# A change to a kernel

A Trainium2 kernel in raw Bass. Each change is traced through the code before it is run; then its result is given, and at the end why.

## The inputs

From the reference program:

~~~python
kernel_name = 'mk_audio_tower_d2_tok_aud1d768_r4_7265b9'
~~~

The reference program's inputs, by name, type and shape:

~~~text
x: float32 [64, 4000]
L0_tok_mel_filters: float32 [40, 51]
L0_tok_dct: float32 [13, 40]
L0_tok_w_proj: float32 [13, 192]
L0_tok_b_proj: float32 [192]
L0_attn_w_qkv: float32 [576, 192]
L0_ffn_w_in: float32 [1024, 192]
L0_ffn_g_in: float32 [192]
L0_ffn_w_out: float32 [192, 512]
L0_ffn_g_out: float32 [512]
L1_attn_w_qkv: float32 [192, 2304]
L1_attn_w_out: float32 [768, 192]
L1_attn_b_out: float32 [192]
L1_ffn_ln_w: float32 [192]
L1_ffn_w_router: float32 [192, 16]
L1_ffn_wi: float32 [16, 192, 768]
L1_ffn_wo: float32 [16, 768, 192]
~~~

## The kernel

This version passes the check below. Parts that the changes do not touch are left out, as marked.

~~~python
import concourse.bass as bass
from concourse import mybir
from contextlib import ExitStack
F32, BF16, I32 = mybir.dt.float32, mybir.dt.bfloat16, mybir.dt.int32
U32 = mybir.dt.uint32
ALU = mybir.AluOpType
ACT = mybir.ActivationFunctionType
AX = mybir.AxisListType
CLIPS, SAMPLES, FRAME, HOP = 64, 4000, 100, 160
SEQ, DIM = 25, 192
TOKENS = CLIPS * SEQ
ROWS = 5 * SEQ
NT = -(-TOKENS // ROWS)
# ... lines 14 to 25 left out
RES, GATE = 256, 448
# ... lines 27 to 46 left out
    def put(name, value, rows=128):
# ... lines 48 to 73 left out
def at_least(eng, sem, n):
    if not (isinstance(n, int) and n <= 0):
        eng.wait_ge(sem, n)
def capped(n, top=NT):
    return min(n, top) if isinstance(n, int) else n
def pipeline(eng, stages, tiles):
    top = max(lag for _, lag in stages)
    def step(s):
        for stage, lag in stages:
            if not isinstance(s, int) or 0 <= s - lag < tiles:
                stage(s - lag)
    for s in range(top + 1):
        step(s)
    with eng.Fori(top + 1, tiles) as s:
        step(s)
    for s in range(tiles, tiles + top):
        step(s)
# ... lines 91 to 94 left out
def build(nc, x, consts, melT, dct, w_proj, b_proj, w_qkv0, w_in, g_in, w_out0, g_out,
          w_qkv1, w_out1, b_out, ln_w, w_router, experts, out, rows_dram):
    ctx = ExitStack()
    with ctx:
# ... lines 99 to 101 left out
        def sem(name):
            if name not in sems:
                sems[name] = ctx.enter_context(nc.semaphore(name))
            return sems[name]
# ... lines 106 to 108 left out
        def C(name, rows=128):
# ... lines 110 to 134 left out
            def take(n, dt=F32, rows=128):
                words = n if dt is not BF16 else -(-n // 2)
                a = big[0:rows, at[0]:at[0] + words]
                at[0] += words
                assert at[0] <= 8 * PAIR
                return a if dt is F32 else a.bitcast(dt)[:, 0:n]
            return take, at
        EARLY = 6 * PAIR
        take, early_end = carve(0)
        qkv = take(NT * 3 * DIM, rows=ROWS).rearrange("p (t n) -> p t n", t=NT)
        scores0 = take(NT * WIDE, BF16, ROWS).rearrange("p (t n) -> p t n", t=NT)
        v16 = take(NT * DIM, BF16, ROWS).rearrange("p (t n) -> p t n", t=NT)
        nv16 = take(NT * DIM, BF16, ROWS).rearrange("p (t n) -> p t n", t=NT)
        above = [take(WIDE // 2, BF16, ROWS) for _ in range(2)]
        below = [take(WIDE // 2, BF16, ROWS) for _ in range(2)]
        melT_sb = take(MELS, rows=2 * BINS)
        dct_sb = take(MELS, rows=MFCC)
        wproj_sb = take(DIM, rows=MFCC)
        w_emb = take(DIM, rows=MELS)
        wq0 = take(2 * 3 * DIM, rows=KC).rearrange("p (c n) -> p c n", c=2)
        frame = take(FRAME, rows=ROWS)
        frameT = take(ROWS, rows=FRAME)
        power = take(ROWS, rows=2 * BINS)
        logmel = take(ROWS, rows=MELS)
        hn = take(DIM, rows=ROWS)
        hnT = take(2 * ROWS, rows=KC).rearrange("p (c n) -> p c n", c=2)
        assert early_end[0] <= EARLY, early_end[0]
        take, _ = carve(EARLY)
        win_raw = take(2 * 2 * HID0, rows=KC).rearrange("p (c n) -> p c n", c=2)
        wout_raw = take(4 * DIM).rearrange("p (c n) -> p c n", c=4)
        l1sum = take(NT * 3 * HEADS, rows=ROWS).rearrange("p (t n) -> p t n", t=NT)
        l1inv = take(NT * 3 * HEADS, rows=ROWS)
        l1ratio = take(NT * 3 * HEADS, rows=ROWS)
        l1unit = take(NT * 3 * HEADS, rows=ROWS)
        unit = take(3 * DIM, rows=ROWS)
        whole = take(3 * DIM, rows=ROWS)
        qk_pad = take(2 * HEADS * 32, BF16, ROWS)
        qkT0 = take(6 * ROWS, BF16)
        junk16 = take(WIDE, BF16, ROWS)
        abs0 = take(NT, rows=ROWS)
        take, _ = carve(EARLY)
        xq = take(DIM, BF16, ROWS)
        xz = take(DIM, rows=ROWS)
        xqT = take(2 * ROWS, BF16, KC)
        egate = take(HID0, rows=ROWS)
        ug = take(HID0, rows=ROWS)
# ... lines 181 to 187 stand in the diff
        probs = take(WIDE, rows=ROWS)
        probsT = take(WIDE, rows=ROWS)
        outT = take(6 * ROWS)
        nT = take(2 * ROWS, rows=KC)
        row = sb("row", [ROWS, ROWLEN])
        h3 = row[:, RES:RES + DIM]
        heads_mem = sb("heads_mem", [128, NT * 128])
        prod = heads_mem[0:ROWS, 0:INNER]
        dev = heads_mem[0:ROWS, INNER:2 * INNER]
        mean64 = sb("mean64", [ROWS, D1])
        var64 = sb("var64", [ROWS, D1])
        ivar64 = sb("ivar64", [ROWS, D1])
        logv = sb("logv", [ROWS, D1])
        stats6 = sb("stats6", [ROWS, 6])
        rowmax, nmax, rsum, factor = (sb(n, [ROWS, HEADS]) for n in ("rowmax", "nmax", "rsum", "factor"))
        def reuse_of(mem, size):
            spot = [0]
            def take(n, dt=F32, rows=128):
                words = n if dt is not BF16 else -(-n // 2)
                a = mem[0:rows, spot[0]:spot[0] + words]
                spot[0] += words
                assert spot[0] <= size
                return a if dt is F32 else a.bitcast(dt)[:, 0:n]
            return take
        reuse = reuse_of(w1_mem, 6 * INNER)
        slot_rows = [reuse(ROWLEN) for _ in range(4)]
        rowsT = [reuse(2 * SLOTS) for _ in range(2)]
        hid = reuse(FF)
        hidT = reuse(FF)
        y_out = [reuse(DIM) for _ in range(2)]
        token_at = reuse(NT * NS, rows=ROWS).rearrange("p (t s) -> p t s", t=NT)
        reuse = reuse_of(wo1[:, :, :].rearrange("p c n -> p (c n)"), 6 * DIM)
        onehot16 = reuse(NT * EXPERTS, BF16, ROWS)
        hot = reuse(NT * EXPERTS, rows=ROWS).rearrange("p (t e) -> p t e", t=NT)
        where = reuse(NT * EXPERTS, rows=ROWS).rearrange("p (t e) -> p t e", t=NT)
        cmp13 = reuse(EXPERTS * NT).rearrange("p (e k) -> p e k", e=EXPERTS)
        cmp16 = reuse(EXPERTS * EXPERTS).rearrange("p (a b) -> p a b", a=EXPERTS)
        lane_hot = heads_mem[0:ROWS, :].rearrange("p (t l) -> p t l", t=NT)
        cmp28 = sb("cmp28", [128, NS, EXPERTS])[:, :, :]
        best, pos, lane_f, tile_f = (sb(n, [ROWS, NT])[:, :] for n in ("best", "pos", "lane_f", "tile_f"))
        pos_i, lane_i, tile_i = (sb(n, [ROWS, NT], I32)[:, :] for n in ("pos_i", "lane_i", "tile_i"))
        cnt, ntile, base, base128, ends = (sb(n, [128, EXPERTS])[:, :]
                                           for n in ("cnt", "ntile", "base", "base128", "ends"))
        expert, odd, pair2, own_f, both_f = (
            sb(n, [128, NS])[:, :] for n in ("expert", "odd", "pair2", "own_f", "both_f"))
        mine = sb("mine", [128, NS + 4])
# ... lines 234 to 271 left out
        def _(sp):
# ... lines 273 to 306 left out
            pipeline(sp, [(store_row, 0)], NT)
# ... lines 308 to 312 left out
        def _(pe):
# ... lines 314 to 361 left out
            pipeline(pe, [(frame_turn, 0), (mel, 1), (hn_turn, 2),
# ... lines 363 to 391 left out
            pipeline(pe, [(qk_turn, 0), (scores0_mm, 1)], NT)
# ... lines 393 to 411 left out
            pipeline(pe, [(pv0(0), 0), (pv0(1), 0)], NT)
            pe.wait_ge(sem("h1"), 2 * NT)
            pe.wait_ge(sem("in_attn1"), 48)
            def x2_turn(t):
                pe.wait_ge(sem("x2"), t + 1)
                at_least(pe, sem("logits"), t - 3)
                for c in range(2):
                    mm = pe.transpose(bank[1][0:KC, c * ROWS:(c + 1) * ROWS],
                                      x2[:, c * KC:(c + 1) * KC], ident[0:ROWS, 0:ROWS])
                mm.then_inc(sem("x2_turned"), 1)
            def qk1(t):
# ... lines 423 to 431 left out
            def xq_turn(t):
# ... lines 433 to 457 left out
            def probs_turn(t):
# ... lines 459 to 465 left out
            def project1(t):
                pe.wait_ge(sem("outT"), t + 1)
                at_least(pe, sem("h3"), t)
# ... lines 469 to 482 left out
            def normed_turn(t):
# ... lines 484 to 494 left out
                    for c in range(2):
                        mm = pe.matmul(bank[3 + half][0:ROWS, 0:384], x2T[:, c, :],
                                       w1[:, c, 2 * INNER + half * 384:2 * INNER + (half + 1) * 384],
                                       start=(c == 0), stop=(c == 1))
                mm.then_inc(sem("v1_mm"), 1)
            def router_mm(t):
                pe.wait_ge(sem("nT"), t + 1)
                for c in range(2):
                    mm = pe.matmul(bank[1][0:ROWS, 0:EXPERTS], nT[:, c * ROWS:(c + 1) * ROWS],
                                   router[:, c, :], start=(c == 0), stop=(c == 1))
                mm.then_inc(sem("router_mm"), 1)
            def yq_turn(t):
                pe.wait_ge(sem("yq"), t + 1)
                pe.wait_ge(sem("xqT"), t + 1)
                for c in range(4):
                    mm = pe.transpose(bank16[0][:, c * PITCH16:c * PITCH16 + ROWS],
                                      yq[:, c * 128:(c + 1) * 128], ident16[0:ROWS, 0:ROWS])
                mm.then_inc(sem("yq_turned"), 1)
            def scores1(t):
                at_least(pe, sem("probsT"), 3 * t)
                pe.wait_ge(sem("qkT1"), 3 * (t + 1))
                for b in range(3):
                    mm = pe.matmul(bank[5 + b][0:ROWS, 0:4 * ROWS], ident16[0:ROWS, 0:ROWS],
                                   other16[:, :].unsqueeze(1).to_broadcast([ROWS, 4, ROWS]),
                                   start=True, stop=False)
                mm.then_inc(sem("mask_mm"), 1)
                pe.wait_ge(sem("mask_mm"), t + 1)
                def one(n):
                    head = ORDER1[n]
                    p, j = 64 * (head % 2), head // 2
                    return pe.matmul(bank[5 + n // 4][0:ROWS, (n % 4) * ROWS:(n % 4 + 1) * ROWS],
                                     qkT1[p:p + 64, j * ROWS:(j + 1) * ROWS],
                                     qkT1[p:p + 64, (6 + j) * ROWS:(7 + j) * ROWS],
                                     start=False, stop=(n % 4 == 3))
                one(8)
                one(9).then_inc(sem("even_heads"), 1)
                for n in range(8):
                    mm = one(n)
                    if n % 4 == 3:
                        mm.then_inc(sem("scores1_mm"), 1)
                pe.wait_ge(sem("even_heads"), t + 1)
                one(10)
                one(11).then_inc(sem("scores1_mm"), 1)
            def ffn_out(t):
                pe.wait_ge(sem("yqT"), t + 1)
                for c in range(4):
# ... lines 541 to 547 stand in the diff
            rank = bank[2][0:ROWS, 0:NT * EXPERTS]
            real = [ROWS] * (NT - 1) + [LAST]
            hot16 = lambda i, n=ROWS: onehot16[0:n, i * EXPERTS:(i + 1) * EXPERTS]
            for i in range(NT):
                o = rank[:, i * EXPERTS:(i + 1) * EXPERTS]
                pe.matmul(o, tri16[0:real[i], 0:ROWS], hot16(i, real[i]), start=True, stop=(i == 0))
                for before in range(i):
                    pe.matmul(o, ones16[0:ROWS, 0:ROWS], hot16(before), start=False,
                              stop=(before == i - 1))
            for i in range(NT):
                mm = pe.matmul(bank[3][:, 0:EXPERTS], ones16[0:real[i], :],
                               onehot16[0:real[i], i * EXPERTS:(i + 1) * EXPERTS],
                               start=(i == 0), stop=(i == NT - 1))
            mm.then_inc(sem("rank_mm"), 1)
            pe.wait_ge(sem("lanes"), 1)
            for i in range(NT):
                mm = pe.matmul(bank[4][:, 0:NS], lane_hot[0:real[i], i, :], token_at[0:real[i], i, :],
                               start=(i == 0), stop=(i == NT - 1))
            mm.then_inc(sem("slots_mm"), 1)
            pe.wait_ge(sem("picks"), 1)
            pe.wait_ge(sem("in_experts"), 8 * 16)
            def rows_turn(s, p):
                pe.wait_ge(sem(f"rows_in{p}"), 4 * (s - p) + 16)
                at_least(pe, sem("rowsT"), 2 * s)
                for c in range(2):
                    mm = pe.transpose(bank[0][:, c * SLOTS:(c + 1) * SLOTS],
                                      slot_rows[p][:, c * 128:(c + 1) * 128], ident)
                mm.then_inc(sem("rows_turned"), 1)
            def expert_in(s, p):
                own = pe.value_load(picks[0:1, bass.ds(s, 1)], min_val=0, max_val=7 * PAIR + BLOCK)
                both = pe.value_load(picks[0:1, bass.ds(s + NS + 1, 1)], min_val=0,
                                     max_val=7 * PAIR + 2 * BLOCK)
                pe.wait_ge(sem("rowsT"), 2 * (s + 1))
                at_least(pe, sem("hid"), 2 * s)
                for half in range(2):
                    pe.matmul(bank[1 + half][:, 0:384], rowsT[p % 2][:, 0:SLOTS],
                              big[:, bass.ds(own + half * 384, 384)], start=True, stop=False)
                    mm = pe.matmul(bank[1 + half][:, 0:384], rowsT[p % 2][:, SLOTS:2 * SLOTS],
                                   big[:, bass.ds(both + half * 384, 384)], start=False, stop=True)
                    mm.then_inc(sem("expert_in_mm"), 1)
            def hid_turn(s, p):
                pe.wait_ge(sem("hid"), 2 * (s + 1))
                at_least(pe, sem("hidT"), 2 * s)
                for c in range(6):
                    mm = pe.transpose(bank[3 + c // 3][:, (c % 3) * SLOTS:(c % 3 + 1) * SLOTS],
                                      hid[:, c * 128:(c + 1) * 128], ident)
# ... lines 594 to 606 left out
        def _(act):
# ... lines 608 to 639 left out
            pipeline(act, [(frame_copy, 0), (log, 1), (hnT_copy, 2), (square, 0), (qkv_copy, 2)], NT)
# ... lines 641 to 650 left out
            pipeline(act, [(qkT0_copy, 0), (abs_sum, 1)], NT)
            def x2T_copy(t):
                act.wait_ge(sem("x2_turned"), t + 1)
# ... lines 654 to 656 left out
            def log_var(t):
# ... lines 658 to 671 left out
            def outT_copy(t):
# ... lines 673 to 676 left out
            def gate_sigmoid(t):
# ... lines 678 to 681 left out
                link(act.activation(egate, bank[4][0:ROWS, :], ACT.Exp, scale=small[0:ROWS, 12:13]))
                act.activation(yz, bank[3][0:ROWS, :], ACT.Copy, scale=small[0:ROWS, 13:14])\
                    .then_inc(sem("up"), 1)
                link(act.activation(egate, egate, ACT.Ln, bias=C("ones", ROWS)[:, 0:1]))
                act.activation(egate, egate, ACT.Exp, scale=-1.0).then_inc(sem("egate"), 1)
            def y_square(t):
                act.wait_ge(sem("y"), t + 1)
                act.activation(egate, ug, ACT.Square, accum_out=small[0:ROWS, 41:42])\
                    .then_inc(sem("ysum"), 1)
            def probsT_copy(t):
                at_least(act, sem("pv1_mm"), t)
                for b in range(3):
                    act.wait_ge(sem("probs_turned"), 3 * t + b + 1)
                    copy(probsT[:, b * 500:(b + 1) * 500], bank[5 + b][0:ROWS, 0:500])\
                        .then_inc(sem("probsT"), 1)
            def nT_copy(t):
                act.wait_ge(sem("normed_turned"), t + 1)
                at_least(act, sem("router_mm"), t)
                copy(nT, bank[1][0:KC, 0:2 * ROWS]).then_inc(sem("nT"), 1)
            def vx_copy(t):
                act.wait_ge(sem("v1_mm"), t + 1)
                at_least(act, sem("pv1_mm"), t)
                for half in range(2):
                    ins = copy(vx[:, half * 6:half * 6 + 6, 0:D1],
                               bank[3 + half][0:ROWS, 0:384].rearrange("p (h d) -> p h d", d=D1))
                ins.then_inc(sem("vx"), 1)
            def dev_square(t):
                act.wait_ge(sem("dev"), t + 1)
                act.activation(dev, dev, ACT.Square).then_inc(sem("sq"), 1)
            def router_exp(t):
                act.wait_ge(sem("logits"), t + 1)
                act.activation(small[0:ROWS, 44:60], tile_of(logits, t), ACT.Exp,
                               bias=small[0:ROWS, 43:44], accum_out=small[0:ROWS, 42:43])\
                    .then_inc(sem("router_exp"), 1)
            def yqT_copy(t):
                act.wait_ge(sem("yq_turned"), t + 1)
                at_least(act, sem("ffn_out_mm"), t)
                copy(by_chunk(yqT), turned16(4)).then_inc(sem("yqT"), 1)
            def softmax_exp(t):
                at_least(act, sem("probs_turned"), 3 * t)
                for n in range(HEADS):
                    if n % 4 == 0:
                        act.wait_ge(sem("rowmax"), 3 * t + n // 4 + 1)
                    ins = act.activation(probs[:, n * ROWS:(n + 1) * ROWS],
                                         bank[5 + n // 4][0:ROWS, (n % 4) * ROWS:(n % 4 + 1) * ROWS],
                                         ACT.Exp, bias=nmax[:, n:n + 1], scale=D1 ** -0.5)
# ... lines 728 to 735 stand in the diff
                for half in range(2):
                    act.wait_ge(sem("expert_in_mm"), 2 * s + half + 1)
                    act.activation(hid[:, half * 384:(half + 1) * 384], bank[1 + half][:, 0:384],
                                   ACT.Relu).then_inc(sem("hid"), 1)
            slot_pipeline(act, [(hid_relu, 1)])
        @block.vector
        def _(v):
            v.wait_ge(sem("in_const"), 16)
            for dst, src in ((ident16, "ident"), (tri16, "tri"), (ones16, "ones")):
                v.tensor_copy(dst[:, :], C(src)).then_inc(sem("ident16"), 1)
            v.tensor_copy(same16[:, :], C("same", ROWS)).then_inc(sem("ident16"), 1)
            v.tensor_copy(other16[:, :], C("other", ROWS)).then_inc(sem("ident16"), 1)
            v.memset(qk_pad, 0.0).then_inc(sem("pads"), 1)
            v.wait_ge(sem("in_wq0"), 16)
            v.tensor_reduce(COLSUM[0:KC, 0:1], wq0, AX.XY, ALU.add, apply_absolute_value=True)\
                .then_inc(sem("colsum"), 1)
            v.wait_ge(sem("in_ffn"), 32)
            v.tensor_reduce(COLSUM[0:KC, 1:2], win_raw, AX.XY, ALU.add, apply_absolute_value=True)\
                .then_inc(sem("colsum"), 1)
            v.tensor_reduce(COLSUM[:, 2:3], wout_raw, AX.XY, ALU.add, apply_absolute_value=True)\
                .then_inc(sem("colsum"), 1)
            link = chain(v, "w_step")
            v.wait_ge(sem("wsum_mm"), 1)
            link(v.tensor_scalar(S_W, bank[6][:, 0:1], 1.0 / (3 * DIM * DIM), 1e-5, ALU.mult, ALU.add))
            link(v.reciprocal(R_W[:, 2:3], S_W))
            link(v.tensor_scalar(wq0, wq0, R_W[0:KC, 2:3], ROUND, ALU.mult, ALU.add))
            link(v.tensor_scalar(wq0, wq0, ROUND, 1.0, ALU.subtract, ALU.min))
            v.tensor_scalar(wq0, wq0, -1.0, None, ALU.max).then_inc(sem("wq0_ternary"), 1)
            v.wait_ge(sem("in_vec"), 80)
            mv = small[0:ROWS, 0:2]
            def statistics(link, src):
                hold(v)
                link(v.bn_stats(stats6[:, :], src))
                hold(v)
                link(v.bn_aggr(mv, stats6[:, :]))
            def rsqrt(name, t):
                v.wait_ge(sem(name + "_rsqrt"), t + 1)
            def embed_norm(t):
                link = chain(v, "embed_step", t, 2)
                v.wait_ge(sem("embed_mm"), t + 1)
                v.tensor_tensor(tile_of(h, t), bank[3][0:ROWS, 0:DIM], bprojb[:, :], ALU.add)\
                    .then_inc(sem("h0"), 1)
                v.wait_ge(sem("h0"), t + 1)
                at_least(v, sem("hn_turned"), t)
                statistics(link, tile_of(h, t))
                v.tensor_scalar(small[0:ROWS, 24:25], mv[:, 1:2], 1e-5, None, ALU.add)\
# ... lines 782 to 790 left out
            pipeline(v, [(embed_norm, 1), (l1_sums, 2)], NT)
# ... lines 792 to 832 left out
                                    bank[1 + r][0:ROWS, 0:375].rearrange("p (h n) -> p h n", h=3),
                                    same16[:, :].unsqueeze(1).to_broadcast([ROWS, 3, ROWS]),
                                    ALU.mult).then_inc(sem("scores0"), 1)
            v.wait_ge(sem("pads"), 1)
            pipeline(v, [(ternary, 0), (mask0, 1)], NT)
            v.wait_ge(sem("wsum_mm"), 2)
            link(v.tensor_scalar(S_IN, bank[7][:, 0:1], 1.0 / (2 * HID0 * DIM), 1e-5, ALU.mult, ALU.max))
            link(v.tensor_scalar(S_OUT, bank[7][:, 1:2], 1.0 / (HID0 * DIM), 1e-5, ALU.mult, ALU.max))
            link(v.reciprocal(R_W[:, 0:2], scal[:, 1:3]))
            link2 = chain(v, "w2_step")
            link2(v.tensor_scalar(win_raw, win_raw, R_W[0:KC, 0:1], ROUND, ALU.mult, ALU.add))
            link2(v.tensor_scalar(win_raw, win_raw, ROUND, 1.0, ALU.subtract, ALU.min))
            v.tensor_scalar(win16[:, :, :], win_raw, -1.0, None, ALU.max).then_inc(sem("win_ternary"), 1)
            link2(v.tensor_scalar(wout_raw, wout_raw, R_W[:, 1:2], ROUND, ALU.mult, ALU.add))
            link2(v.tensor_scalar(wout_raw, wout_raw, ROUND, 1.0, ALU.subtract, ALU.min))
            v.tensor_scalar(wout16[:, :, :], wout_raw, -1.0, None, ALU.max).then_inc(sem("win_ternary"), 1)
            v.wait_ge(sem("abs0_mm"), 1)
            link2(v.tensor_reduce(INT_SUM, bank[5][:, 0:NT], AX.X, ALU.add))
            link2(v.scalar_tensor_tensor(GAIN, S_QKV[:, 0:1], D0 ** -0.5, S_QKV[:, 1:2], ALU.mult, ALU.mult))
            link2(v.tensor_tensor(S_A, INT_SUM, GAIN, ALU.mult))
            link2(v.tensor_scalar(S_A, S_A, 1.0 / (CLIPS * HEADS * SEQ * SEQ), 1e-5, ALU.mult, ALU.add))
            link2(v.reciprocal(IGAIN, GAIN))
            link2(v.scalar_tensor_tensor(T_HI, S_A, 0.5, IGAIN, ALU.mult, ALU.mult))
            link2(v.tensor_scalar(T_LO, T_HI, -1.0, None, ALU.mult))
            link2(v.tensor_tensor(FAC0, S_A, S_QKV[:, 2:3], ALU.mult))
            def thresholds(half):
                def stage(t):
                    at_least(v, sem("pv0_mm"), 2 * t - 1 + half)
                    s = tile_of(scores0, t)[:, half * WIDE // 2:(half + 1) * WIDE // 2]
                    v.tensor_scalar(above[half], s, T_HI[0:ROWS, :], None, ALU.is_gt)
                    v.tensor_scalar(below[half], s, T_LO[0:ROWS, :], None, ALU.is_lt)\
                        .then_inc(sem("above_below"), 1)
                return stage
            def add_attn0(half):
                def stage(t):
                    v.wait_ge(sem("pv0_mm"), 2 * t + half + 1)
                    heads = lambda a: a.rearrange("p (b n) -> p b n", b=3)[:, :, 32 * half:32 * half + 32]
                    v.scalar_tensor_tensor(heads(tile_of(h, t)), heads(bank[6 * half][0:ROWS, 0:DIM]),
                                           FAC0[0:ROWS, :], heads(tile_of(h, t)),
                                           ALU.mult, ALU.add).then_inc(sem("h1"), 1)
                return stage
            pipeline(v, [(thresholds(0), 0), (add_attn0(0), 1), (thresholds(1), 0),
                         (add_attn0(1), 1)], NT)
            v.memset(vx[:, :, D1:D1 + 1], 1.0).then_inc(sem("vx_ones"), 1)
            def quantise(t):
                link = chain(v, "quant_step", t, 7)
# ... lines 879 to 885 stand in the diff
                link(v.scalar_tensor_tensor(xz, x, s(0), ginb[:, :], ALU.subtract, ALU.mult))
                link(v.tensor_reduce(s(5), xz, AX.X, ALU.max, apply_absolute_value=True))
                rsqrt("quant", t)
                link(v.tensor_tensor(s(7), s(5), s(27), ALU.mult))
                link(v.tensor_scalar(s(8), s(7), 1e-5, 1.0 / 127, ALU.max, ALU.mult))
                link(v.reciprocal(s(9), s(8)))
                link2 = chain(v, "quant_step2", t, 5)
                link2(v.tensor_tensor(s(10), s(27), s(9), ALU.mult))
                link2(v.tensor_tensor(s(11), s(8), S_IN[0:ROWS, :], ALU.mult))
                link2(v.tensor_tensor(s(13), s(11), s(11), ALU.mult))
                link2(v.tensor_scalar(s(12), s(11), -1.0, None, ALU.mult))
                link2(v.tensor_scalar(xz, xz, s(10), ROUND, ALU.mult, ALU.add))
                at_least(v, sem("xq_turned"), t)
                v.tensor_scalar(xq, xz, ROUND, None, ALU.subtract).then_inc(sem("xq"), 1)
            def silu(t):
                s = lambda a: small[0:ROWS, a:a + 1]
                link = chain(v, "y_step", t, 1)
                v.wait_ge(sem("up"), t + 1)
                v.tensor_tensor(ug, bank[4][0:ROWS, :], yz, ALU.mult).then_inc(sem("hidden_read"), 1)
                v.wait_ge(sem("hidden_read"), t + 1)
                v.wait_ge(sem("egate"), t + 1)
                v.tensor_tensor(ug, ug, egate, ALU.mult).then_inc(sem("y"), 1)
                v.wait_ge(sem("y"), t + 1)
                link(v.tensor_tensor(yz, ug, goutb[:, :], ALU.mult))
                v.wait_ge(sem("ysum"), t + 1)
                v.tensor_scalar(s(28), s(41), 1.0 / HID0, 1e-6, ALU.mult, ALU.add)\
                    .then_inc(sem("y_var"), 1)
                v.tensor_reduce(s(14), yz, AX.X, ALU.max, apply_absolute_value=True)\
                    .then_inc(sem("ymax"), 1)
            def quantise_y(t):
                s = lambda a: small[0:ROWS, a:a + 1]
                link = chain(v, "y_step2", t, 6)
                v.wait_ge(sem("ymax"), t + 1)
                rsqrt("y", t)
                link(v.tensor_tensor(s(17), s(14), s(29), ALU.mult))
                link(v.tensor_scalar(s(18), s(17), 1e-5, 1.0 / 127, ALU.max, ALU.mult))
                link(v.reciprocal(s(19), s(18)))
                link(v.tensor_tensor(s(20), s(19), s(29), ALU.mult))
                link(v.tensor_scalar(yz, yz, s(20), ROUND, ALU.mult, ALU.add))
                at_least(v, sem("yq_turned"), t)
                v.tensor_scalar(yq, yz, ROUND, None, ALU.subtract).then_inc(sem("yq"), 1)
                link(v.tensor_tensor(s(21), s(18), S_OUT[0:ROWS, :], ALU.mult))
            def add_ffn_norm(t):
                link = chain(v, "x2_step", t, 2)
                v.wait_ge(sem("ffn_out_mm"), t + 1)
                v.scalar_tensor_tensor(tile_of(h, t), bank[0][0:ROWS, FFN_OUT:FFN_OUT + DIM], small[0:ROWS, 21:22],
                                       tile_of(h, t), ALU.mult, ALU.add).then_inc(sem("h2"), 1)
                v.wait_ge(sem("h2"), t + 1)
                at_least(v, sem("x2_turned"), t)
# ... lines 935 to 937 left out
                rsqrt("x2", t)
                v.tensor_scalar(x2, tile_of(h, t), mv[:, 0:1], small[0:ROWS, 31:32],
                                ALU.subtract, ALU.mult).then_inc(sem("x2"), 1)
            def row_max(t):
# ... lines 942 to 950 left out
            def product(t):
# ... lines 952 to 963 left out
            def mean_heads(t):
# ... lines 965 to 971 left out
            def variance(t):
# ... lines 973 to 977 left out
            def gate_heads(t):
                link = chain(v, "gate_step", t, 3)
                v.wait_ge(sem("scaled"), t + 1)
                link(v.tensor_reduce(factor[:, :], dev.rearrange("p (h d) -> p h d", h=HEADS),
                                     AX.X, ALU.add))
                v.wait_ge(sem("logvar"), t + 1)
                link(v.tensor_scalar(small[0:ROWS, 22:23], small[0:ROWS, 40:41], -1.0,
                                     -0.5 * D1 * LOG2PI, ALU.mult, ALU.add))
                link(v.tensor_scalar(factor[:, :], factor[:, :], 0.25 * (HEADS - 1),
                                     small[0:ROWS, 22:23], ALU.mult, ALU.add))
                v.tensor_tensor(prod.rearrange("p (h d) -> p h d", h=HEADS),
                                prod.rearrange("p (h d) -> p h d", h=HEADS),
                                factor[:, :].unsqueeze(2).to_broadcast([ROWS, HEADS, D1]),
                                ALU.mult).then_inc(sem("gated"), 1)
            def add_attn1_norm(t):
                link = chain(v, "h3_step", t, 5)
                v.wait_ge(sem("project1_mm"), t + 1)
                at_least(v, sem("row_stored"), 16 * t)
                v.tensor_tensor(h3, bank[2][0:ROWS, 0:DIM], tile_of(h, t), ALU.add)\
                    .then_inc(sem("h3"), 1)
                v.wait_ge(sem("h3"), t + 1)
                link(v.tensor_tensor(h3, h3, boutb[:, :], ALU.add))
                s = lambda a: small[0:ROWS, a:a + 1]
                x3 = tile_of(h, t)
                statistics(link, h3)
                link(v.tensor_scalar(s(33), s(1), 1 + 1e-6, 1e-11, ALU.mult, ALU.add))
                v.tensor_scalar(s(32), s(1), 1e-5, None, ALU.add).then_inc(sem("h3_var"), 1)
                rsqrt("h3", t)
                v.scalar_tensor_tensor(row[:, 0:DIM], h3, s(0), lnwb[:, :], ALU.subtract, ALU.mult)\
                    .then_inc(sem("h3_centred"), 1)
                link(v.tensor_scalar(x3, h3, s(0), s(34), ALU.subtract, ALU.mult))
                v.wait_ge(sem("h3_centred"), t + 1)
                v.tensor_scalar(row[:, 0:DIM], row[:, 0:DIM], s(35), None, ALU.mult)\
                    .then_inc(sem("normed"), 1)
                v.wait_ge(sem("normed"), t + 1)
                v.tensor_copy(row[:, DIM:DIM + 64], row[:, 128:DIM])
                v.tensor_tensor(h3, x3, h3, ALU.add).then_inc(sem("row_dup"), 1)
            def router_max(t):
                v.wait_ge(sem("router_mm"), t + 1)
                link = chain(v, "router_step", t, 2)
                lg = tile_of(logits, t)
                link(v.tensor_copy(lg, bank[1][0:ROWS, 0:EXPERTS]))
                hold(v)
                link(v.tensor_reduce(small[0:ROWS, 23:24], lg, AX.X, ALU.max))
                v.tensor_scalar(small[0:ROWS, 43:44], small[0:ROWS, 23:24], -1.0, None, ALU.mult)\
                    .then_inc(sem("logits"), 1)
            def router_prob(t):
                v.wait_ge(sem("router_exp"), t + 1)
                v.wait_ge(sem("row_dup"), t + 1)
# ... lines 1027 to 1035 stand in the diff
            lg = logits[:, :, :]
            link(v.tensor_reduce(best, lg, AX.X, ALU.max))
            link(v.tensor_tensor(hot, lg, best.unsqueeze(2).to_broadcast(grid), ALU.is_equal))
            link(v.tensor_tensor(hot, hot, C("rev", ROWS).unsqueeze(1).to_broadcast(grid), ALU.mult))
            link(v.tensor_reduce(best, hot, AX.X, ALU.max))
            link(v.tensor_tensor(hot, hot, best.unsqueeze(2).to_broadcast(grid), ALU.is_equal))
            v.tensor_copy(onehot16, hot.rearrange("p t e -> p (t e)")).then_inc(sem("onehot"), 1)
            v.wait_ge(sem("rank_mm"), 1)
            link(v.tensor_copy(cnt, bank[3][:, 0:EXPERTS]))
            link(v.tensor_tensor(cmp13, cnt.unsqueeze(2).to_broadcast([128, EXPERTS, NT]),
                                 C("count").unsqueeze(1).to_broadcast([128, EXPERTS, NT]), ALU.is_gt))
            link(v.tensor_reduce(ntile, cmp13, AX.X, ALU.add))
            link(v.tensor_tensor(cmp16, ntile.unsqueeze(1).to_broadcast([128, EXPERTS, EXPERTS]),
                                 C("below").rearrange("p (a b) -> p a b", a=EXPERTS), ALU.mult))
            link(v.tensor_reduce(base, cmp16, AX.X, ALU.add))
            link(v.tensor_scalar(base128, base, float(SLOTS), None, ALU.mult))
            link(v.tensor_tensor(where, bank[2][0:ROWS, 0:NT * EXPERTS]
                                 .rearrange("p (t e) -> p t e", e=EXPERTS),
                                 base128[0:ROWS, :].unsqueeze(1).to_broadcast(grid), ALU.add))
            link(v.tensor_tensor(where, where, hot, ALU.mult))
            link(v.tensor_reduce(pos, where, AX.X, ALU.add))
            link(v.tensor_copy(pos_i, pos))
            link(v.tensor_scalar(lane_i, pos_i, SLOTS - 1, None, ALU.bitwise_and))
            link(v.tensor_scalar(tile_i, pos_i, 7, None, ALU.logical_shift_right))
            link(v.tensor_copy(lane_f, lane_i))
            link(v.tensor_copy(tile_f, tile_i))
            link(v.tensor_tensor(lane_hot, C("lane", ROWS).unsqueeze(1).to_broadcast([ROWS, NT, 128]),
                                 lane_f.unsqueeze(2).to_broadcast([ROWS, NT, 128]), ALU.is_equal))
            link(v.tensor_tensor(token_at, C("slot", ROWS).unsqueeze(1).to_broadcast([ROWS, NT, NS]),
                                 tile_f.unsqueeze(2).to_broadcast([ROWS, NT, NS]), ALU.is_equal))
            v.tensor_tensor(token_at, token_at, C("token", ROWS).unsqueeze(2)
                            .to_broadcast([ROWS, NT, NS]), ALU.mult).then_inc(sem("lanes"), 1)
            link(v.tensor_tensor(ends, base, ntile, ALU.add))
            link(v.tensor_tensor(cmp28, ends.unsqueeze(1).to_broadcast([128, NS, EXPERTS]),
                                 C("slot").unsqueeze(2).to_broadcast([128, NS, EXPERTS]), ALU.is_le))
            link(v.tensor_reduce(expert, cmp28, AX.X, ALU.add))
            link(v.tensor_scalar(expert, expert, float(EXPERTS - 1), None, ALU.min))
            link(v.tensor_copy(expert_i, expert))
            link(v.tensor_scalar(odd_i, expert_i, 1, None, ALU.bitwise_and))
            link(v.tensor_copy(odd, odd_i))
            link(v.tensor_tensor(pair2, expert, odd, ALU.subtract))
            link(v.tensor_scalar(own_f, pair2, PAIR / 2.0, None, ALU.mult))
            link(v.tensor_scalar(both_f, own_f, float(2 * BLOCK), None, ALU.add))
            link(v.scalar_tensor_tensor(own_f, odd, float(BLOCK), own_f, ALU.mult, ALU.add))
            link(v.tensor_scalar(mine[:, 0:NS], odd, C("side"), None, ALU.is_equal))
            v.tensor_copy(picks[:, 0:NS], own_f)
            v.tensor_copy(picks[:, NS + 1:2 * NS + 1], both_f).then_inc(sem("picks"), 1)
            v.wait_ge(sem("slots_mm"), 1)
            link(v.tensor_copy(slot_f, bank[4][:, 0:NS]))
            link(v.tensor_scalar(empty, slot_f, 0.0, float(4 * TOKENS), ALU.is_equal, ALU.mult))
            link(v.scalar_tensor_tensor(slot_f, slot_f, -1.0, empty, ALU.add, ALU.add))
            for p in range(4):
                v.memset(slot_rows[p], 0.0).then_inc(sem("slots"), 1)
            v.tensor_copy(slot_i, slot_f).then_inc(sem("slots"), 1)
            def rowsT_copy(s, p):
                v.wait_ge(sem("rows_turned"), s + 1)
                at_least(v, sem("expert_in_mm"), 2 * (s - 1))
                v.tensor_copy(rowsT[p % 2][:, 0:SLOTS], bank[0][:, 0:SLOTS]).then_inc(sem("rowsT"), 1)
                m = mine[:, s:s + 1] if isinstance(s, int) else mine[:, bass.ds(s, 1)]
                v.tensor_scalar(rowsT[p % 2][:, SLOTS:2 * SLOTS], bank[0][:, SLOTS:2 * SLOTS], m, None,
                                ALU.mult).then_inc(sem("rowsT"), 1)
            def hidT_copy(s, p):
                at_least(v, sem("expert_out_mm"), s)
                for half in range(2):
                    v.wait_ge(sem("hid_turned"), 2 * s + half + 1)
                    v.tensor_copy(hidT[:, half * 384:(half + 1) * 384], bank[3 + half][:, 0:384])\
                        .then_inc(sem("hidT"), 1)
            def combine(s, p):
                v.wait_ge(sem("expert_out_mm"), s + 1)
                at_least(v, sem(f"y_stored{p % 2}"), 8 * (s - p % 2))
                r = slot_rows[p]
                v.scalar_tensor_tensor(y_out[p % 2], bank[5][:, 0:DIM], r[:, GATE:GATE + 1],
                                       r[:, RES:RES + DIM], ALU.mult, ALU.add)\
                    .then_inc(sem("y_slots"), 1)
            slot_pipeline(v, [(rowsT_copy, 0), (hidT_copy, 2), (combine, 2)])
        @block.gpsimd
        def _(g):
            def powers(name, a, n=1):
                def stage(t):
                    g.wait_ge(sem(name + "_var"), t + 1)
                    g.tensor_tensor(small[0:ROWS, a + n:a + 2 * n], small[0:ROWS, a:a + n],
                                    C("minus_half", ROWS)[:, 0:n], ALU.pow)\
                        .then_inc(sem(name + "_rsqrt"), 1)
                return stage
            g.wait_ge(sem("in_const"), 16)
            pipeline(g, [(powers("embed", 24), 0)], NT)
            prod3 = prod.rearrange("p (h d) -> p h d", h=HEADS)
            dev3 = dev.rearrange("p (h d) -> p h d", h=HEADS)
            def deviation(t):
                g.wait_ge(sem("mean"), t + 1)
                g.tensor_tensor(dev3, prod3, mean64[:, :].unsqueeze(1).to_broadcast([ROWS, HEADS, D1]),
                                ALU.subtract).then_inc(sem("dev"), 1)
            def scale_squares(t):
# ... lines 1129 to 1135 stand in the diff
            def gather(s):
                if s >= 4:
                    g.wait_ge(sem("y_slots"), s - 3)
                g.indirect_dma_start(slot_rows[s % 4], None, rows_dram,
                                     bass.IndirectOffsetOnAxis(ap=slot_i[:, s:s + 1], axis=0),
                                     bounds_check=TOKENS - 1, oob_is_err=False)\
                    .then_inc(sem(f"rows_in{s % 4}"), 16)
            for s in range(4):
                gather(s)
            for s in range(NS):
                if s + 4 < NS:
                    gather(s + 4)
                g.wait_ge(sem("y_slots"), s + 1)
                g.indirect_dma_start(out_rows, bass.IndirectOffsetOnAxis(ap=slot_i[:, s:s + 1], axis=0),
                                     y_out[s % 2], None,
                                     bounds_check=TOKENS - 1, oob_is_err=False)\
                    .then_inc(sem(f"y_stored{s % 2}"), 16)
            for p in range(2):
                g.wait_ge(sem(f"y_stored{p}"), 8 * NS)
        for name, n, steps in chains:
            assert not steps or n[0] == steps, (name, n[0], steps)
def kernel(**inputs):
    import numpy as np
    import concourse.bacc as bacc
    from concourse.bass_utils import run_bass_kernel_spmd
    nc = bacc.Bacc("TRN2", target_bir_lowering=False, num_devices=1)
    arrays, args = {}, []
    def give(name, a):
        a = np.ascontiguousarray(a)
        arrays[name] = a
        args.append(nc.dram_tensor(name, a.shape, mybir.dt.from_np(a.dtype), kind="ExternalInput").ap())
    def chunks(w, rows):
        return w.reshape(-1, rows, w.shape[1]).transpose(1, 0, 2)
    i = {k: np.asarray(v) for k, v in inputs.items()}
    give("in_x", i["x"])
    give("in_consts", constants())
    mel = i["L0_tok_mel_filters"].T
    give("in_melT", np.concatenate([mel, mel], 0))
    give("in_dct", i["L0_tok_dct"])
    give("in_w_proj", i["L0_tok_w_proj"])
    give("in_b_proj", i["L0_tok_b_proj"])
    give("in_w_qkv0", chunks(i["L0_attn_w_qkv"].T, KC))
    give("in_w_in", chunks(i["L0_ffn_w_in"].T, KC))
    give("in_g_in", i["L0_ffn_g_in"])
    give("in_w_out0", chunks(i["L0_ffn_w_out"].T, 128))
# ... lines 1181 to 1196 left out
~~~

## The check

Each version is built for the chip and then run in the instruction-level simulator with its race detector on. The run must end, and the outputs must be finite and agree with the reference within bounds. A version can fail by a data race, a semaphore race, a deadlock, NaN or inf, wrong values, a read of memory that it has not written, or a refusal by the build. The simulator fills memory that was never written with NaN and refuses most reads of bytes that still belong to an earlier tile.

## Change 1, to the kernel above

~~~diff
--- before.py
+++ after.py
@@ -181,7 +181,7 @@
         yz = take(HID0, rows=ROWS)
         yq = take(HID0, BF16, ROWS)
         yqT = take(4 * ROWS, BF16)
-        x2 = xz
+        x2 = take(DIM, rows=ROWS)
         x2T = take(2 * ROWS, rows=KC).rearrange("p (c n) -> p c n", c=2)
         qkT1 = take(12 * ROWS)
         vx = take(HEADS * (D1 + 1), rows=ROWS).rearrange("p (h d) -> p h d", h=HEADS)
@@ -541,7 +541,7 @@
                     mm = pe.matmul(bank[0][0:ROWS, FFN_OUT:FFN_OUT + DIM], yqT[:, c * ROWS:(c + 1) * ROWS],
                                    wout16[:, c, :], start=(c == 0), stop=(c == 3))
                 mm.then_inc(sem("ffn_out_mm"), 1)
-            pipeline(pe, [(x2_turn, 1), (qk1, 1), (normed_turn, 4), (xq_turn, 0), (probs_turn, 2),
+            pipeline(pe, [(x2_turn, 1), (qk1, 1), (xq_turn, 0), (probs_turn, 2), (normed_turn, 4),
                           (ffn_in, 0), (router_mm, 4), (scores1, 1), (gated_turn, 3),
                           (pv1, 2), (yq_turn, 0), (project1, 3), (ffn_out, 0), (v1, 1)], NT)
             pe.wait_ge(sem("onehot"), 1)
@@ -728,8 +728,8 @@
                 ins.then_inc(sem("probs"), 1)
             act.preload_act_table_set("natural_log_exp_and_others")
             pipeline(act, [(x2T_copy, 1), (dev_square, 3), (qkT1_copy, 1), (xqT_copy, 0),
-                           (nT_copy, 4), (probsT_copy, 2), (log_var, 3), (gate_sigmoid, 0),
-                           (router_exp, 4), (y_square, 0), (outT_copy, 3), (yqT_copy, 0),
+                           (log_var, 3), (probsT_copy, 2), (nT_copy, 4), (gate_sigmoid, 0),
+                           (y_square, 0), (router_exp, 4), (outT_copy, 3), (yqT_copy, 0),
                            (softmax_exp, 1), (vx_copy, 1)], NT)
             def hid_relu(s, p):
                 at_least(act, sem("hid_turned"), 2 * s)
@@ -879,7 +879,6 @@
                 s = lambda a: small[0:ROWS, a:a + 1]
                 v.wait_ge(sem("h1"), 2 * (t + 1))
                 x = tile_of(h, t)
-                at_least(v, sem("x2_turned"), t)
                 statistics(link, x)
                 v.tensor_scalar(s(26), s(1), 1 + 1e-6, 1e-11, ALU.mult, ALU.add)\
                     .then_inc(sem("quant_var"), 1)
@@ -1027,9 +1026,9 @@
                 v.reciprocal(row[:, GATE:GATE + 1], small[0:ROWS, 42:43]).then_inc(sem("row_ready"), 1)
             v.memset(row[:, :], 0.0).then_inc(sem("vx_ones"), 1)
             v.wait_ge(sem("vx_ones"), 2)
-            pipeline(v, [(add_attn1_norm, 4), (quantise, 0), (variance, 3), (gate_heads, 3),
-                         (router_max, 4), (silu, 0), (router_prob, 4), (quantise_y, 0),
-                         (row_max, 1), (product, 2), (add_ffn_norm, 0), (mean_heads, 2)], NT)
+            pipeline(v, [(quantise, 0), (variance, 3), (add_attn1_norm, 4), (gate_heads, 3),
+                         (silu, 0), (router_max, 4), (router_prob, 4), (quantise_y, 0),
+                         (product, 2), (row_max, 1), (add_ffn_norm, 0), (mean_heads, 2)], NT)
             link = chain(v, "route_step")
             v.wait_ge(sem("logits"), NT)
             grid = [ROWS, NT, EXPERTS]
@@ -1129,7 +1128,7 @@
                 g.wait_ge(sem("ivar"), t + 1)
                 g.tensor_tensor(dev3, dev3, ivar64[:, :].unsqueeze(1).to_broadcast([ROWS, HEADS, D1]),
                                 ALU.mult).then_inc(sem("scaled"), 1)
-            pipeline(g, [(powers("h3", 32, 2), 4), (powers("quant", 26), 0), (scale_squares, 3),
+            pipeline(g, [(powers("quant", 26), 0), (powers("h3", 32, 2), 4), (scale_squares, 3),
                          (powers("y", 28), 0), (powers("x2", 30), 0), (deviation, 2)], NT)
             g.wait_ge(sem("slots"), 5)
             g.wait_ge(sem("row_stored"), 16 * NT)
~~~

### Trace

1. Hunks in order.
 - `x2` becomes its own `take(DIM, rows=ROWS)`: 192 more words in the late carve of `big`, and every later take moves by 192.
 - PE pipeline: `normed_turn` (lag 4) goes behind `xq_turn` and `probs_turn`.
 - ACT pipeline: `log_var` and `probsT_copy` go ahead of `nT_copy`, and `y_square` ahead of `router_exp`.
 - `quantise` loses `at_least(v, sem("x2_turned"), t)`.
 - Vector pipeline: `add_attn1_norm` goes behind `quantise` and `variance`, `silu` ahead of `router_max`, and `product` ahead of `row_max`.
 - Pool pipeline: the "quant" power goes ahead of the "h3" power.

2. Space. The assert is `at[0] <= 8 * PAIR`, and this carve starts at `6 * PAIR`, so 2·PAIR words are available. ROWS = 125, DIM = 192, HEADS = 12, D1 = 64, WIDE = 1500; HID0 = 512, from the full bank copied into `egate`. Sums: xq 96, xz 288, xqT 413, egate 925, ug 1437, yz 1949, yq 2205, yqT 2455, x2 2647, x2T 2897, qkT1 4397, vx 5177, probs 6677, probsT 8177, outT 8927, nT 9177.

3. PAIR itself is in a left-out line. `both_f` sits 2·BLOCK into a pair, and halves of 384 give FF = 768, so the input weights of a pair take 3·768 = 2304 words. The output weights are 768 by 192, six chunks of 192 per expert, 2304 for two. PAIR is then 4608 and 2·PAIR is 9216. In bytes the sum is 36708 against 36864, 156 to spare. The old sum, 8985, already needs PAIR of at least 4493, which agrees with 4608. The assert holds on that reconstruction.

4. New overlays. The other late carve ends at: win_raw 2048, wout_raw 2816, l1sum 3284, l1inv 3752, l1ratio 4220, l1unit 4688, unit 5264, whole 5840, qk_pad 6224, qkT0 6599, junk16 7349, abs0 7362. `x2` (2455 to 2647) lies over wout_raw, whose last reader is the Vector op into `wout16`, long before on the same queue and ahead of many waited steps. `vx` now covers 4397 to 5177, over l1unit and unit only; before it covered l1ratio as well. `probs` gains 78 words of junk16, which is layer-0 scratch; the ones memset and the first `softmax_exp` come after the layer-0 pipeline, behind `h1` and `pv0_mm`. The expert weights land over the same two pairs; `vx` crossed the boundary at 4608 before (4205 to 4985) and crosses it now. The SP lines are left out, but the set of buffers in each pair is not enlarged.

5. Does `quantise` without the `x2_turned` wait overwrite something PE still reads? The wait guarded `xz`, which was `x2`. Now `x2_turn(t)` reads the separate `x2`, and `xz` is read only by Vector ops. The write of `x2` in `add_ffn_norm` keeps `at_least(v, sem("x2_turned"), t)`. For t = 1: `x2` is rewritten only after `x2_turn(0)`, count 1. For t = 12 the count needed is 12. This one is closed by that kept line.

6. Did the removed wait order anything else? `quantise(t)` writes `s(12)` and `s(13)`, which `gate_sigmoid(t-1)` reads on ACT. `silu(t-1)` waited for `up` and `egate` at t, so those reads are over. `xq` has `at_least(v, sem("xq_turned"), t)`. `s(26)` and `s(27)` are tied by `rsqrt("quant", t-1)`.

7. `mv` is shared by three norms. At step 1 the `x2` op of tile 0 reads `mv`, then `quantise(1)` runs `bn_stats` and `bn_aggr`. Could `bn_aggr` overwrite `mv` too soon? Both are on the same Vector queue, which the Trainium skill's PSUM page calls strict FIFO, and `link` chains `bn_aggr` behind `bn_stats` (the body of `chain` is left out). In step 4, `quantise(4)` uses `s(0)` in `xz` and `s(1)` in `s(26)`, both before `add_attn1_norm(0)` rewrites `mv`; the `rsqrt` wait and links stand between. The number of links in each stage is unchanged, so the chain asserts hold.

8. PE and PSUM bank 1, steady step s. `x2_turn(s-1)` writes bank 1, `x2T_copy` reads it, `qk1(s-1)` consumes `x2T`, and `normed_turn(s-4)` still follows `qk1`; its body is left out. `router_mm` waits for `nT`, whose copy reads bank 1. The next `x2_turn(t)` waits `logits >= t-3`; at s = 8, t = 7 needs 4, which is `router_max(3)` from step 7. So the logits have been read out.

9. Bank 2: `xq` once implied that `add_attn1_norm(s-4)` had read `project1`. Now it does not. Which PE work falls in that gap? Only `xq_turn`, and `probs_turn` (banks 5 to 7, as `probsT_copy` shows). `normed_turn` comes next and waits on `normed`, which is after the read; `project1` has `at_least(pe, sem("h3"), t)`. Nothing visible writes bank 2 in the gap.

10. Deadlock, step 4 by hand.
 - Vector `quantise(4)` needs the quant power, now first on Pool. Then `xq`, PE `xq_turn(4)`, and ACT `xqT_copy`.
 - Vector `variance(1)` needs ACT `dev_square(1)`, queued near the front, fed by `deviation(1)` in step 3. ACT `log_var(1)` follows `xqT_copy(4)`.
 - `add_attn1_norm(0)` needs `project1(0)` from step 3 and the h3 power, second on Pool, before `scale_squares(1)`. That order matches Vector, where `gate_heads(1)` needs `scaled` afterwards.
 - PE `probs_turn(2)` needs `probs` from step 3; ACT `probsT_copy(2)` precedes `nT_copy(0)`, as `probs_turn` precedes `normed_turn`.
 - `ffn_in(4)`, `gate_sigmoid(4)`, `silu(4)`: `silu` waits for `ysum`, and `y_square` follows `gate_sigmoid` directly. Had `router_exp` stayed ahead, it would have waited for `router_max` behind `silu`; both moved together.
 - `router_max(0)`, then `router_exp(0)`, then `router_prob(0)`: consistent.

11. `product(2)` before `row_max(3)`: `pv1(2)` follows `scores1(3)` and `gated_turn(1)` on PE, and `gated_turn` needs `gate_heads(1)`, already issued. `softmax_exp(3)` is later on ACT and waits `rowmax`; nothing before `product` depends on it. PE `yq_turn(4)` needs `quantise_y(4)`, ahead of both. `nmax` being rewritten is still behind `scores1_mm`, which follows `probsT` of the tile before. `add_ffn_norm(4)` waits `ffn_out_mm`, after `project1(1)`; `outT_copy(1)` precedes `yqT_copy(4)`. No cycle appears. In the first steps the lagged stages are absent on all engines alike; in steps 13 to 16 the leading ones are, with the same relative order.

12. Weighing. No fault appears on the printed lines. The riskiest new access is the write of `xz` in `quantise(t)` while `x2_turn(t-1)` may be running, closed by `x2 = take(DIM, rows=ROWS)`. The next risks are the space margin of 39 words and unseen waits in `qk1`, `product` and `variance`. The forecast is that the version passes.

Verdict before the run: it passes the check (chance of passing: 86 in 100).

### Result

The version passed the check.

## Why change 1 passed

A near version deadlocked:

~~~text
DeadlockException: Deadlock detected!
simulate(): machine quiescent with 50 timeline(s) still parked — deadlock:
  core 0 I-2721: parked on SemWait { wait: SyncWait { sync_type: semaphore, id: 153, ant_name: Some("logits"), wait_mode: sem_ge_imm, wait_value: Some(1), wait_reg: None }, receive_overhead_ns: 8 }
  core 0 I-3853: parked on SemWait { wait: SyncWait { sync_type: semaphore, id: 198, ant_name: Some("ysum"), wait_mode: sem_ge_imm, wait_value: Some(5), wait_reg: None }, receive_overhead_ns: 7 }
[cut]
~~~

From that version to this one:

~~~diff
--- before.py
+++ after.py
@@ -730,5 +730,5 @@
             pipeline(act, [(x2T_copy, 1), (dev_square, 3), (qkT1_copy, 1), (xqT_copy, 0),
                            (log_var, 3), (probsT_copy, 2), (nT_copy, 4), (gate_sigmoid, 0),
-                           (router_exp, 4), (y_square, 0), (outT_copy, 3), (yqT_copy, 0),
+                           (y_square, 0), (router_exp, 4), (outT_copy, 3), (yqT_copy, 0),
                            (softmax_exp, 1), (vx_copy, 1)], NT)
             def hid_relu(s, p):
~~~

The place most easily broken is step 4 of the unrolled start, where Vector runs `silu(4)` before `router_max(0)`. `silu` waits for `ysum` at 5. Only `y_square(4)` makes that increment, on ACT. `router_max(0)` raises `logits` to 1, which `router_exp(0)` awaits on ACT.

The code holds because ACT lists `(y_square, 0), (router_exp, 4)`. `gate_sigmoid(4)` gives `egate`, Vector's first half of `silu` gives `y`, and `y_square(4)` gives `ysum`. Then `silu` ends, `router_max(0)` runs, and `router_exp(0)` finds its semaphore.

The near version had `router_exp` first. Its message prints both sides of the ring: one instruction parked on `logits` at 1, another on `ysum` at 5. Those values match tile 0 at lag 4 and tile 4 at lag 0. The two instructions are likely the waits of `router_exp(0)` and `silu(4)`, since the message does not name the engines. Each stood in front of the increment that the other needed.

The rule comes from the code: each engine issues its stages in list order, so a wait blocks every later stage on that engine.

The removed `x2_turned` wait is safe because `x2 = take(DIM, rows=ROWS)` separates it from `xz`, and `add_ffn_norm` keeps its own `at_least`.

On a chip. No chip run of this version is shown, and a pass in the simulator leaves that open.

The trace in hindsight. Step 10 decided it: "Had `router_exp` stayed ahead, it would have waited for `router_max` behind `silu`" is the ring that the near version's message shows, with `logits` 1 and `ysum` 5.

One count is false. Step 7 says "`mv` is shared by three norms"; `embed_norm` uses it as well, so there are four. The three are those of this pipeline, and the conclusion stands. Step 7 also puts the `x2` op of tile 0 at step 1; `add_ffn_norm` has lag 0, so Vector issues that op in step 0, still ahead of `quantise(1)`.

The word sums of steps 2 and 4 recount to 9177 and 7362. Step 3's PAIR of 4608 was reconstructed, not printed; the pass settles that the build's assert held, not the exact margin. Steps 4, 8, 9 and 11 leaned on left-out bodies (the expert loads, `normed_turn`, `qk1`, `row_max`, `product`); the pass settles them for the simulator only.

To carry over. When stages are reordered on one engine's static pipeline list, check every pair of engines that exchange semaphores in both directions within a step: putting `silu` ahead of `router_max` on Vector requires `y_square` ahead of `router_exp` on ACT.
